# A change to a kernel

A Trainium2 kernel in raw Bass for eight cores. Each change is traced through the code before it is run; then its result is given, and at the end why.

## The inputs

From the reference program:

~~~python
kernel_name = 'mk_macaron_d1_jaxref_1024_40c268'
def setup_inputs(seed: int = 0):
    np.random.seed(seed)
    _w = jnp.asarray
    def _L0_attn_setup():
        import math
        import jax, jax.numpy as jnp
        import numpy as np
        D = 1024
        B, L = (4, 4096)
        def _linear(x, W, b):
            return jnp.einsum('bld,ed->ble', x, W) + b
        def _ma_k_activation(x, k=0.02):
            x = x / math.sqrt(x.shape[-1])
            return jax.nn.sigmoid(x * k)
        def _ma_q_activation(x):
            x = -x / math.sqrt(x.shape[-1])
            return -jnp.where(x >= 0, x, 0.02 * x)
        key = jax.random.key(seed)
        ks = jax.random.split(key, 9)
        s = 1.0 / math.sqrt(D)
        return {'x': jax.random.normal(ks[0], (B, L, D), dtype=jnp.float32), 'Wq1': jax.random.uniform(ks[1], (D, D), jnp.float32, -s, s), 'bq1': jax.random.uniform(ks[2], (D,), jnp.float32, -s, s), 'Wk1': jax.random.uniform(ks[3], (D, D), jnp.float32, -s, s), 'bk1': jax.random.uniform(ks[4], (D,), jnp.float32, -s, s), 'Wk2': jax.random.uniform(ks[5], (D, D), jnp.float32, -s, s), 'bk2': jax.random.uniform(ks[6], (D,), jnp.float32, -s, s), 'Wproj': jax.random.uniform(ks[7], (D, D), jnp.float32, -s, s), 'bproj': jax.random.uniform(ks[8], (D,), jnp.float32, -s, s)}
    _L0_attn_in = _L0_attn_setup()
    def _L0_ffn_setup():
        import jax, jax.numpy as jnp
        import numpy as np
        HIDDEN = 1024
        INNER = 4096
        def _weight_quant(w):
            scale = 1.0 / jnp.clip(jnp.mean(jnp.abs(w)), 1e-05)
            wq = jnp.clip(jnp.round(w * scale), -1.0, 1.0) / scale
            return w + jax.lax.stop_gradient(wq - w)
        def _act_quant(x):
            scale = 127.0 / jnp.clip(jnp.max(jnp.abs(x), axis=-1, keepdims=True), 1e-05)
            xq = jnp.clip(jnp.round(x * scale), -128.0, 127.0) / scale
            return x + jax.lax.stop_gradient(xq - x)
        def _bitlinear(x, w):
            return jnp.einsum('bsi,oi->bso', _act_quant(x), _weight_quant(w))
        key = jax.random.key(seed)
        k0, k1, k2, k3 = jax.random.split(key, 4)
        x = jax.random.normal(k0, (4, 2048, HIDDEN), dtype=jnp.float32)
        w_gate = jax.random.normal(k1, (INNER, HIDDEN), dtype=jnp.float32) / np.sqrt(HIDDEN)
        w_up = jax.random.normal(k2, (INNER, HIDDEN), dtype=jnp.float32) / np.sqrt(HIDDEN)
        w_down = jax.random.normal(k3, (HIDDEN, INNER), dtype=jnp.float32) / np.sqrt(INNER)
        return {'x': x, 'w_gate': w_gate, 'w_up': w_up, 'w_down': w_down}
    _L0_ffn_in = _L0_ffn_setup()
    _d = {
        "L0_attn_x": _L0_attn_in["x"],
        "L0_attn_Wq1": _L0_attn_in["Wq1"],
        "L0_attn_bq1": _L0_attn_in["bq1"],
        "L0_attn_Wk1": _L0_attn_in["Wk1"],
        "L0_attn_bk1": _L0_attn_in["bk1"],
        "L0_attn_Wk2": _L0_attn_in["Wk2"],
        "L0_attn_bk2": _L0_attn_in["bk2"],
        "L0_attn_Wproj": _L0_attn_in["Wproj"],
        "L0_attn_bproj": _L0_attn_in["bproj"],
        "L0_ffn_w_gate": _L0_ffn_in["w_gate"],
        "L0_ffn_w_up": _L0_ffn_in["w_up"],
        "L0_ffn_w_down": _L0_ffn_in["w_down"],
    }
    _x0 = _d["L0_attn_x"]
    _d["L0_attn_x"] = jax.random.normal(jax.random.fold_in(jax.random.key(seed), 1), (8, 4096, 1024), dtype=_x0.dtype)
    del _x0
    return _d
~~~

## The kernel

This version passes the check below. Parts that the changes do not touch are left out, as marked.

~~~python
import numpy as np
from contextlib import ExitStack
import concourse.bass as bass
import concourse.mybir as mybir
from concourse.bass_utils import run_bass_kernel_spmd
F32 = mybir.dt.float32
I32 = mybir.dt.int32
BF16 = mybir.dt.bfloat16
FP8 = mybir.dt.float8e4
AF = mybir.ActivationFunctionType
ALU = mybir.AluOpType
AXX = mybir.AxisListType.X
# ... lines 13 to 17 left out
D = 1024
# ... lines 19 to 22 left out
RING = (28, 36)
KB = 1024
# ... lines 25 to 34 left out
class Queue:
# ... lines 36 to 40 left out
    def wait_ge(self, sig, key):
        v = sig.value(key)
        if self.passed.get(sig, 0) >= v:
            return
        self.passed[sig] = v
        if self.open is not None:
            self.e.wait_ge(*self.open)
        self.open = (sig.h, v)
        if not self.attach:
            self.flush()
# ... lines 51 to 54 left out
    def run(self, ins):
        if self.open is not None:
            ins.wait_op(self.open[0], self.open[1], "sem-ge")
            self.open = None
        return ins
    def then_inc(self, ins, sig, key):
        self.run(ins).then_inc(sig.h, sig.step)
        sig.n += sig.step
        sig.now[key] = sig.n
# ... lines 64 to 148 left out
def emit(nc, st, L, counts):
    NC = L // CT
    NA = L // AT
# ... lines 152 to 163 left out
    bpr = nc.dram_tensor("bpr", [D], F32, kind="ExternalInput")
    x1_hbm = nc.dram_tensor("x1s", [L, D], F32, kind="Internal")
    tern_hbm = [nc.dram_tensor(f"tern{i}", [128, 32768], FP8, kind="Internal") for i in range(3)]
    wdf_hbm = nc.dram_tensor("wdf", [128, 57344], FP8, kind="Internal")
    src_of = [x_hbm, x1_hbm]
    dst_of = [x1_hbm, y_hbm]
    te, ve, se, ge, sy = nc.tensor, nc.vector, nc.scalar, nc.gpsimd, nc.sync
    T, V, S, G, Y = Queue(te, False), Queue(ve, True), Queue(se, True), Queue(ge, False), Queue(sy, False)
    def sig(name, step=1):
        return Signal(st, nc, name, counts, step)
    t_mean, t_dg, t_mx, t_spread, t_qx = sig("t_mean"), sig("t_dg"), sig("t_mx"), sig("t_spread"), sig("t_qx")
    t_gate, t_up, t_down = sig("t_gate"), sig("t_up"), sig("t_down")
    t_turn, t_proj, t_out = sig("t_turn"), sig("t_proj"), sig("t_out")
    v_small, v_bank7, v_gate, v_h, v_max = sig("v_small"), sig("v_bank7"), sig("v_gate"), sig("v_h"), sig("v_max")
    v_tq, v_evac, v_qx, v_tern = sig("v_tq"), sig("v_evac"), sig("v_qx"), sig("v_tern")
    v_kv, v_scank, v_scankv, v_mix, v_scan2 = sig("v_kv"), sig("v_scank"), sig("v_scankv"), sig("v_mix"), sig("v_scan2")
    s_out, v_comb = sig("s_out"), sig("v_comb")
    s_aq, s_sx, g_form, v_fm = sig("s_aq"), sig("s_sx"), sig("g_form"), sig("v_fm")
    t_seven = sig("t_seven")
    d_fm = [sig(f"d_fm{i}", 16) for i in range(3)]
    d_wdf = [sig(f"d_wdf{i}", 16) for i in range(4)]
    d_copy = [sig(f"d_cp{i}", 16) for i in range(3)]
    d_wd = [sig(f"d_wd{i}", 16) for i in range(4)]
    s_abs, s_mag, s_tern, s_xd, s_bank6 = sig("s_abs"), sig("s_mag"), sig("s_tern"), sig("s_xd"), sig("s_bank6")
    s_silu, s_habs, s_round = sig("s_silu"), sig("s_habs"), sig("s_round")
    s_norm, s_vb, s_k, s_q, s_k2, s_rec = (sig("s_norm"), sig("s_vb"), sig("s_k"), sig("s_q"), sig("s_k2"),
                                           sig("s_rec"))
# ... lines 191 to 197 stand in the diff
    d_add = [sig(f"d_add{i}", 16) for i in range(2)]
    d_slot = [sig(f"d_sl{i}", 16) for i in range(16)]
    d_keep = [sig(f"d_keep{i}", 16) for i in range(2)]
    d_w = [sig(f"d_w{i}", 16) for i in range(5)]
    d_xt = [sig(f"d_xt{i}", 16) for i in range(4)]
    d_rw = [sig(f"d_rw{i}", 16) for i in range(8)]
    def at(name, shape, dt, off):
        assert BASE + off + int(np.prod(shape[1:])) * mybir.dt.size(dt) <= 229344, name
        return nc.alloc_sbuf_tensor_at(name, shape, dt, offset=BASE + off)
    O_WG, O_WU, O_WD = 0, 32 * KB, 64 * KB
    WG = at("wg8", [128, 8, INNER], FP8, O_WG)
    WU = at("wu8", [128, 8, INNER], FP8, O_WU)
    WD = at("wd8", [128, 32, D], FP8, O_WD)
    O_H = 96 * KB
    hring = at("hring", [128, RING[0] * 2, CT], F32, O_H)
    hring2 = at("hring2", [128, RING[1] * 2, CT], F32, O_WD + 16 * KB)
    hs = [[h[:, 2 * i:2 * i + 2, :] for i in range(n)] for h, n in zip((hring, hring2), RING)]
    hq = [hring[:, 2 * i, :].bitcast(BF16).rearrange("p (a b) -> p a b", a=2) for i in range(RING[0])]
    hf = [hring2[:, 2 * i:2 * i + 2, :].rearrange("p a b -> p (a b)").bitcast(BF16) for i in range(RING[1])]
    WDF = [at(f"wdf{i}", [128, 4096], FP8, O_WD + i * 4096) for i in range(4)]
    o = O_H + RING[0] * 2048
    O_XR = o
    xr = [at(f"xr{i}", [128, D], F32, o + i * 4096) for i in range(2)]
    o += 8192
# ... lines 222 to 228 left out
    o += 4096
    s2b = [at(f"s2b{i}", [128, CT], F32, o + i * 1024) for i in range(2)]
    o += 2048
    O_KEEP = o
    xp = [at(f"xp{i}", [128, D], F32, o + i * 4096) for i in range(2)]
    o += 8192
    xd = at("xd", [128, D], F32, o)
    o += 4096
    qx = at("qx", [128, D], BF16, o)
    o += 2048
    aq = [at(f"aq{i}", [128, 8, CT], BF16, o + i * 4096) for i in range(2)]
    o += 8192
    O_AQ1 = o - 4096
    cgb = [at(f"cgb{i}", [128, CT], F32, o + i * 1024) for i in range(2)]
    o += 2048
    dg = at("dg", [128, 2, 128], F32, o)
    o += 1024
    ident = at("ident", [128, 128], F32, o)
    o += 512
    identb = at("identb", [128, 128], BF16, o)
    o += 256
    ones = at("ones", [128, 2, 128], F32, o)
    o += 1024
    sm = at("sm", [128, 320], F32, o)
# ... lines 253 to 262 stand in the diff
    c_2eps = sm[:, 1:2]
    c_nmag = sm[:, 2:3]
    wmean = [sm[:, 5 + 4 * m:6 + 4 * m] for m in range(3)]
    rsc = [sm[:, 6 + 4 * m:7 + 4 * m] for m in range(3)]
    cmb = [sm[:, 7 + 4 * m:8 + 4 * m] for m in range(3)]
    asum = [sm[:, 16 + 16 * m:32 + 16 * m] for m in range(3)]
    asr = sm[:, 64:65]
    stt_ = [sm[:, 66 + 12 * t:78 + 12 * t] for t in range(2)]
    mv = sm[:, 90:94].rearrange("p (t k) -> p t k", t=2)
    vep, yy, tt_, negm = sm[:, 94:96], sm[:, 96:98], sm[:, 98:100], sm[:, 100:102]
    cmax, pt1, rp = sm[:, 102:104], sm[:, 104:106], sm[:, 106:108]
    aqs, bqs, cgc = sm[:, 108:110], sm[:, 110:112], sm[:, 112:114]
    cus = [sm[:, 114 + 2 * i:116 + 2 * i] for i in range(2)]
    hm, hc, s2s = sm[:, 118:120], sm[:, 120:122], sm[:, 122:124]
    cdv = [sm[:, 124 + 2 * i:126 + 2 * i] for i in range(2)]
    bsb = sm[:, 128:152]
    kcc, kvc, s2c = sm[:, 152:160], sm[:, 160:168], sm[:, 168:176]
    oac, tqc = sm[:, 176:184], sm[:, 184:192]
    rs_tab = sm[:, 192:224]
    nm_tab = sm[:, 224:256]
    yst = [sm[:, 256 + 12 * t:268 + 12 * t] for t in range(2)]
    ymv = sm[:, 280:284].rearrange("p (t k) -> p t k", t=2)
    yve, yyy, ytt = sm[:, 284:286], sm[:, 286:288], sm[:, 288:290]
    ps = st.enter_context(nc.psum_tensor("ps", [128, 8, 512], F32))
    psb = ps[:, :, :].bitcast(BF16)
    def bank(b):
# ... lines 289 to 297 stand in the diff
    abs_scr = at("absscr", [128, 2048], BF16, O_XR + 8192)
    half = {}
    for k, off in ((15, O_XR), (10, O_H + 2 * 8192), (7, O_WD + 3 * 8192)):
        for i in range(2):
            half[k, i] = at(f"half{k}_{i}", [128, D], F32, off + i * 4096)
    d_half = {h: sig(f"d_hf{h[0]}_{h[1]}", 16) for h in half}
    wg_b = at("wgb", [128, 8, 2 * D], BF16, O_WG)
    wu_b = at("wub", [128, 8, 2 * D], BF16, O_WU)
    wk_t, wk2_t = wg_b[:, :, 0:D], wg_b[:, :, D:2 * D]
    wq_t, wp_t = wu_b[:, :, 0:D], wu_b[:, :, D:2 * D]
    OB = [at(f"ob{i}", [128, 8, AT], BF16, O_WD + i * 8192) for i in range(2)]
    OUT = [at(f"out{i}", [128, D], F32, O_WD + 16 * KB + i * 4096) for i in range(2)]
    OA = [at(f"oa{i}", [128, AT + 1], F32, O_XR + 16416 + i * 2080) for i in range(3)]
    KB_ = [at(f"kb{i}", [128, AT], F32, O_H + i * 2048) for i in range(3)]
    KV = [at(f"kv{i}", [128, AT], F32, O_H + 6144 + i * 2048) for i in range(3)]
    K2 = [at(f"kk{i}", [128, AT], F32, O_H + 12288 + i * 2048) for i in range(3)]
    EB = [at(f"eb{i}", [128, AT], F32, O_H + 18432 + 8224 + i * 2048) for i in range(2)]
    XNT = [at(f"xnt{i}", [128, 8, AT + 1], BF16, a) for i, a in enumerate((O_XR + 8192, O_H + 18432))]
    VBG = [at(f"vb{i}", [128, 4, AT], F32, a)
           for i, a in enumerate([O_H + (32 + 8 * i) * KB for i in range(3)] + [O_WD + 24 * KB])]
    TQ = [at(f"tqa{i}", [128, AT + 1], F32, a) for i, a in enumerate((O_XR, O_AQ1, O_XR + 4096))]
    XT = [at(f"xt{i}", [128, D], F32, O_KEEP + i * 4096) for i in range(4)]
    srcs = [wgt, wut, wdt]
    dsts = [WG, WU, WD]
    up_early = [(12, 4), (13, 5), (14, 6), (15, 7)]
# ... lines 323 to 335 left out
    def piece_src(m, j):
        if m < 2:
            ob, icg = divmod(j, 2)
            return bass.AP(srcs[m], icg * 4 * 128 * INNER + ob * 512,
                           [[INNER, 128], [128 * INNER, 4], [1, 512]])
        return bass.AP(srcs[m], j * 2 * 128 * D, [[D, 128], [128 * D, 2], [1, D]])
# ... lines 342 to 373 left out
                tern_done(q, 2, 5)
                q.wait_ge(v_tern, (2, "tile", 20))
                q.wait_ge(s_tern, (2, "tile", 21))
    FORMS = [(lambda j: j * 1536 + 1024, (0, 0), (1, 1), ALU.add),
             (lambda j: 24576 + j * 1024, (1, 0), (0, 0), ALU.subtract),
             (lambda j: 24576 + j * 1024 + 512, (0, 1), (1, 1), ALU.subtract),
             (lambda j: 40960 + j * 1024, (1, 0), (1, 1), ALU.add),
             (lambda j: 40960 + j * 1024 + 512, (0, 0), (0, 1), ALU.add)]
    def form_at(c, p):
        n = (c - 2) * NP + p
        return n // 2 if n >= 0 and n % 2 == 0 and n // 2 < 5 * NP else None
    def forms_saved(q):
        for i in range(3):
            q.wait_ge(d_fm[i], max(k for k in range(5 * NP) if k % 3 == i))
        for i in range(3):
            q.wait_ge(d_copy[i], 0)
    def down_bank(c, t2):
        return 0 if c == NC - 1 and t2 == 0 else 4
    def first_tq(q, s):
        if s == 1:
            q.wait_ge(t_up, (0, NC - 1, NP - 1))
        else:
            q.wait_ge(d_st[s // 2], (0, NC - 1, s // 2))
            q.wait_ge(v_small, ("ystat", NC - 1, s // 2, 1))
    def sync_program():
# ... lines 399 to 417 stand in the diff
            piece(1, j, k)
        for j, k in up_kept:
            if k >= 8:
                tern_done(Y, 0, k)
            else:
                Y.wait_ge(s_abs, (1, k + 8))
            piece(1, j, k)
        for j in range(16):
            tern_done(Y, 0, j)
        Y.then_inc(sy.dma_start(out=tern_hbm[0].ap(), in_=WG[:, :, :].rearrange("p a b -> p (a b)")), d_keep[0], 0)
        def again(j):
            if j in up_again:
                tern_done(Y, 1, j)
                piece(1, up_again[j], up_slot[j], (1, up_again[j], "again"))
        for j in range(4):
            again(j)
        def down_piece(i):
            j = dn_order[i]
            k = dn_slot[j]
            if i < 8:
                tern_done(Y, 1, {8: 6, 4: 12, 9: 7, 10: 8, 15: 11, 5: 13, 6: 14, 7: 15}[k])
            else:
                Y.wait_ge(s_abs, (2, dn_order[i - 8]))
            piece(2, j, k)
        def down_tile(n, before):
# ... lines 443 to 449 left out
            Y.then_inc(sy.dma_start(out=half[h][:, :], in_=wdt.ap()[n * 128:(n + 1) * 128, :]), d_half[h], n)
        for c in range(NC + 1):
            if c + 1 < NC:
                sync_prep(0, c + 1, only=0)
            for p in range(NP):
# ... lines 455 to 467 left out
                if c == 0:
# ... lines 469 to 474 left out
                    if p == 6:
                        for j in range(16):
                            tern_done(Y, 1, j)
                        Y.then_inc(sy.dma_start(out=tern_hbm[1].ap(), in_=WU[:, :, :].rearrange("p a b -> p (a b)")),
# ... lines 479 to 481 left out
                if c == 1 and p == 12:
                    for j in range(16):
                        tern_done(Y, 2, j)
                    for i in range(2):
                        Y.then_inc(sy.dma_start(out=wdf_hbm.ap()[:, 0:24576].rearrange("p (a b) -> p a b", a=16)
                                                [:, :, 512 * i:512 * i + 512],
                                                in_=WD[:, i:32:2, 512 * i:512 * i + 512]), d_copy[i], 0)
                    Y.then_inc(sy.dma_start(out=tern_hbm[2].ap(), in_=WD[:, :, :].rearrange("p a b -> p (a b)")),
                               d_copy[2], 0)
                if c == NC - 1 and p == 2:
                    for t4 in range(4):
                        sync_xt(0, t4)
                if c == NC and p == 9:
                    for t4 in range(4):
                        sync_xt(1, t4)
                k = form_at(*divmod(c * NP + p - 1, NP))
                if k is not None:
                    Y.wait_ge(v_fm, k)
                    o = FORMS[k % 5][0](k // 5)
                    Y.then_inc(sy.dma_start(out=wdf_hbm.ap()[:, o:o + 512], in_=fm[k % 3][:, :]), d_fm[k % 3], k)
# ... lines 502 to 536 left out
        for t2, hf_ in ((0, 0), (0, 1), (1, 0), (1, 1)):
            r0 = (NC - 1) * CT + t2 * 128
            Y.wait_ge(v_evac, (1, NC - 1, t2, hf_))
            Y.then_inc(sy.dma_start(out=y_hbm.ap()[r0:r0 + 128, hf_ * 512:hf_ * 512 + 512],
# ... lines 541 to 544 left out
    def sync_block(n):
# ... lines 546 to 550 left out
        Y.then_inc(sy.dma_start(out=WDF[n % 4][:, 0:w], in_=wdf_hbm.ap()[:, o:o + w]), d_wdf[n % 4], n)
    def sync_plain(i):
        Y.wait_ge(t_gate, (1, NC - 1, 4 * i + 3))
        Y.then_inc(sy.dma_start(out=WG[:, :, i * D:(i + 1) * D],
                                in_=tern_hbm[2].ap()[:, i * 8 * D:(i + 1) * 8 * D].rearrange("p (a b) -> p a b", a=8)),
                   d_wd[i], 0)
    def sync_prep(f, c, only=None):
        for t2 in range(2):
# ... lines 559 to 565 left out
            Y.then_inc(sy.dma_start(out=xp[t2][:, :], in_=src_of[f].ap()[r0:r0 + 128, :]), d_xp[t2], (f, c))
    def sync_resid(f, c):
        for t2 in range(2):
# ... lines 569 to 583 left out
            Y.then_inc(sy.dma_start(out=xr[t2][:, :], in_=src_of[f].ap()[r0:r0 + 128, :]), d_xr[t2], (f, c))
    def sync_store(f, c, t2):
        r0 = c * CT + t2 * 128
        Y.wait_ge(v_evac, (f, c, t2, 1) if f == 0 else (1, c, ("11", "22")[t2]))
        Y.then_inc(sy.dma_start(out=dst_of[f].ap()[r0:r0 + 128, :], in_=xr[t2][:, :]), d_st[t2], (f, c, t2))
# ... lines 589 to 594 left out
    def sync_xt(c, t4):
        ti = 4 * c + t4
# ... lines 597 to 600 left out
        else:
            Y.wait_ge(t_turn, (c - 1, 2 * t4 + 1))
        Y.wait_ge(d_st[ti % 2], (0, ti // 2, ti % 2))
        Y.then_inc(sy.dma_start(out=XT[t4][:, :], in_=x1_hbm.ap()[ti * 128:(ti + 1) * 128, :]), d_xt[t4], c)
    def sync_tern(m, q, dead):
        Y.wait_ge(*((t_out, (NA - 1, 7)) if dead is None else (t_proj, dead)))
        Y.wait_ge(d_keep[m], 0)
        Y.then_inc(sy.dma_start(out=(WG, WU)[m][:, :, q * D:(q + 1) * D],
# ... lines 609 to 623 left out
    def tensor_program():
# ... lines 625 to 633 left out
        def mean(m):
            T.wait_ge(v_small, ("asr", m))
            bank7(("mean", m))
            T.then_inc(te.matmul(out=ps[:, 7, 0:1], lhsT=ones[:, 0, :], rhs=asr, start=True, stop=True), t_mean, m)
        def spread(sig_, key):
            te.transpose(out=ps[:, 7, 0:128], in_=dg[:, 0, :], identity=ident[:, :])
            T.then_inc(te.transpose(out=ps[:, 7, 128:256], in_=dg[:, 1, :], identity=ident[:, :]), sig_, key)
        def prep(f, c, n):
# ... lines 642 to 645 left out
            if n in (12, 15):
# ... lines 647 to 649 left out
                for ic in range(8):
                    tp = te.transpose(out=psb[:, 6 if c == 0 else 6 + f, ic * 128:(ic + 1) * 128],
                                      in_=qx[:, ic * 128:(ic + 1) * 128], identity=identb[:, :])
                T.then_inc(tp, t_qx, (f, c, t2))
        def gate_up(f, c, p):
# ... lines 655 to 666 left out
            for t2 in range(2):
                i0 = (2 * p + t2) * 128
                for ic in range(8):
                    mm = te.matmul(out=ps[:, k, t2 * CT:(t2 + 1) * CT], lhsT=WG[:, ic, i0:i0 + 128],
# ... lines 671 to 681 left out
            for t2 in range(2):
                i0 = (2 * p + t2) * 128
                for ic in range(8):
                    mm = te.matmul(out=ps[:, 2 + k, t2 * CT:(t2 + 1) * CT], lhsT=WU[:, ic, i0:i0 + 128],
                                   rhs=aq[c % 2][:, ic, :], start=(ic == 0), stop=(ic == 7))
            T.then_inc(mm, t_up, (f, c, p))
        def down(c, t2, pr):
# ... lines 689 to 702 left out
            for i2 in range(2):
                for hf in range(2):
                    mm = te.matmul(out=bank(b + hf), lhsT=hq[sl][:, i2, t2 * 128:(t2 + 1) * 128],
                                   rhs=WD[:, 2 * pr + i2, hf * 512:(hf + 1) * 512],
                                   start=(pr == 0 and i2 == 0), stop=(pr == NP - 1 and i2 == 1))
            T.then_inc(mm, t_down, (0, c, t2, pr))
        def seven(c, b):
# ... lines 710 to 725 left out
            for pr in prs:
                h = hf[ring(1, c, pr)]
# ... lines 728 to 735 left out
                for bk, a, w in terms:
                    mm = te.matmul(out=bank(bk), lhsT=a, rhs=W[:, o + w:o + w + 512],
# ... lines 738 to 740 left out
        def plain(t2, hf_, pr):
# ... lines 742 to 745 left out
            for n in (2 * pr, 2 * pr + 1):
# ... lines 747 to 749 left out
                mm = te.matmul(out=bank(2 * t2 + hf_), lhsT=hf[ring(1, NC - 1, pr)][:, a:a + 128],
                               rhs=WG[:, n % 8, w:w + 512], start=(n == 0), stop=(n == 31))
            T.then_inc(mm, t_down, (1, t2, hf_, pr))
        def ffn(f):
            for c in range(NC + 1):
                for p in range(NP):
# ... lines 756 to 769 left out
                    if p == 0 and c > 0:
                        T.wait_ge(v_max, (f, c - 1, "all"))
                        bank7(("hm", f, c - 1))
                        te.transpose(out=ps[:, 7, 0:128], in_=mx[(c - 1) % 2][:, 0, 0:128], identity=ident[:, :])
                        T.then_inc(te.transpose(out=ps[:, 7, 128:256], in_=mx[(c - 1) % 2][:, 0, 128:256],
# ... lines 775 to 804 left out
        def turn(c, i):
            t4, h = divmod(i, 2)
            T.wait_ge(s_norm, (c, t4))
            bank6(("xnt", c, i))
            for k in range(4):
                tp = te.transpose(out=ps[:, 6, k * 128:(k + 1) * 128],
                                  in_=XT[t4][:, (4 * h + k) * 128:(4 * h + k + 1) * 128], identity=ident[:, :])
            T.then_inc(tp, t_turn, (c, i))
        def project(c, dc, wi):
            s = c * 8 + dc
            b = s % 2
            w, off = ((wk_t, 1), (wq_t, 1), (wk2_t, 0))[wi]
            if s >= 2:
                T.wait_ge((s_k, s_q, s_k2)[wi], s - 2)
            elif wi == 0:
                T.wait_ge(v_evac, (0, NC - 1, 0, s))
            elif wi == 1:
                T.wait_ge(v_h, (0, NC - 1, NP - 2 + s))
            else:
                T.wait_ge(v_evac, (0, NC - 1, 1, s))
            T.wait_ge(d_w[4 if wi == 2 and dc >= 4 else wi], 0)
            T.wait_ge(s_bank6, ("xnt", c, 7))
            if wi == 2:
                T.wait_ge(g_col, c)
            for kc in range(8):
                mm = te.matmul(out=bank(2 * wi + b), lhsT=w[:, kc, dc * 128:(dc + 1) * 128],
                               rhs=XNT[c % 2][:, kc, off:off + AT], start=(kc == 0), stop=(kc == 7))
            T.then_inc(mm, t_proj, (c, dc, wi))
        def out_proj(c, u, b):
            t4, hf = divmod(u, 2)
            if b == 7:
                bank7((c, u), s_out)
            elif u == 1:
                T.wait_ge(s_k2, NA * 8 - 2)
            elif u == 2:
                T.wait_ge(s_k2, NA * 8 - 1)
# ... lines 841 to 853 stand in the diff
        for n in range(16):
            prep(0, 0, n)
        ffn(0)
        units = attn_units()
        for s in range(NA * 8 + 1):
            c, dc = divmod(s, 8)
            if c < NA:
                for wi in range(3):
                    if s >= 2 or wi == 2:
                        project(c, dc, wi)
            if s in units:
                out_proj(*units[s], 7)
            if c + 1 < NA:
                for i in turns(c, dc):
                    turn(c + 1, i)
            if s >= NA * 8 - 8:
                for n in FIRST_PREP["T"][s - NA * 8 + 8]:
                    prep(1, 0, n)
        ffn(1)
    def vector_program():
        def small(ins, key):
            V.then_inc(ins, v_small, key)
        def newton(tag, var, vv, y, tmp, rounds):
            if 0 in rounds:
                small(ve.tensor_scalar(out=vv, in0=var, scalar1=EPS_LN, scalar2=None, op0=ALU.add), (tag, "v"))
                V.wait_ge(v_small, (tag, "v"))
                small(ve.tensor_scalar(out=smi[:, 0:2], in0=vv.bitcast(I32), scalar1=1, scalar2=None,
                                       op0=ALU.logical_shift_right), (tag, "i"))
                V.wait_ge(v_small, (tag, "i"))
                small(ve.tensor_scalar(out=y.bitcast(I32), in0=smi[:, 0:2], scalar1=-1.0, scalar2=float(0x5F3759DF),
                                       op0=ALU.mult, op1=ALU.add), (tag, "y", -1))
            for r in rounds:
                V.wait_ge(v_small, (tag, "y", r - 1))
                small(ve.tensor_tensor(out=tmp, in0=y, in1=y, op=ALU.mult), (tag, "a", r))
                V.wait_ge(v_small, (tag, "a", r))
                small(ve.scalar_tensor_tensor(out=tmp, in0=tmp, scalar=-0.5, in1=vv, op0=ALU.mult, op1=ALU.mult),
                      (tag, "b", r))
                V.wait_ge(v_small, (tag, "b", r))
                small(ve.scalar_tensor_tensor(out=y, in0=tmp, scalar=1.5, in1=y, op0=ALU.add, op1=ALU.mult),
                      (tag, "y", r))
        def mean(m):
            V.wait_ge(s_abs, (m, {0: 15, 1: 5, 2: 5}[m]))
            small(ve.reduce_sum(out=asr, in_=asum[m], axis=AXX), ("asr", m))
# ... lines 897 to 900 left out
            V.run(ve.reciprocal(out=rsc[m], in_=wmean[m]))
            small(ve.tensor_scalar(out=cmb[m], in0=wmean[m], scalar1=1.0 / (254.0 if m == 2 else 127.0),
                                   scalar2=None, op0=ALU.mult), ("cmb", m))
        def tern(m, key, dst, src, view, under):
            V.wait_ge(v_small, ("cmb", m))
            small(ve.tensor_scalar(out=src.bitcast(I32), in0=src, scalar1=rsc[m], scalar2=None, op0=ALU.mult),
# ... lines 907 to 920 left out
        def prep(f, c, n):
            tag = ("x", f, c)
            if n in (1, 2):
                t2 = n - 1
                V.wait_ge(d_xp[t2], (f, c))
                V.run(ve.bn_stats(out=stt_[t2][:, 0:6], in_=xp[t2][:, 0:512]))
                small(ve.bn_stats(out=stt_[t2][:, 6:12], in_=xp[t2][:, 512:1024]), (tag, "st", t2))
            if n == 3:
                for t2 in range(2):
                    V.wait_ge(v_small, (tag, "st", t2))
                    small(ve.bn_aggr(out=mv[:, t2, :], in_=stt_[t2]), (tag, "ag", t2))
                V.wait_ge(v_small, (tag, "ag", 1))
                small(ve.tensor_scalar(out=negm, in0=mv[:, :, 0], scalar1=-1.0, scalar2=None, op0=ALU.mult),
# ... lines 934 to 936 left out
            if n in (7, 9):
                t2 = (n - 7) // 2
                V.wait_ge(s_xd, (f, c, t2, "abs"))
                small(ve.reduce_max(out=cmax[:, t2:t2 + 1], in_=xd[:, :], axis=AXX), (tag, "mx", t2))
            if n == 10:
                V.wait_ge(v_small, (tag, "mx", 1))
                small(ve.tensor_tensor(out=pt1, in0=yy, in1=cmax, op=ALU.mult), (tag, "p0"))
                V.wait_ge(v_small, (tag, "p0"))
                small(ve.tensor_scalar(out=pt1, in0=pt1, scalar1=EPS_Q, scalar2=None, op0=ALU.max), (tag, "p1"))
                V.wait_ge(v_small, (tag, "p1"))
                small(ve.tensor_scalar(out=cgc, in0=pt1, scalar1=cmb[0], scalar2=None, op0=ALU.mult), (tag, "cgc"))
                small(ve.reciprocal(out=rp, in_=pt1), (tag, "rp"))
                small(ve.tensor_scalar(out=cus[c % 2], in0=pt1, scalar1=cmb[1], scalar2=None, op0=ALU.mult),
                      (tag, "cu"))
                V.wait_ge(v_small, (tag, "rp"))
                small(ve.scalar_tensor_tensor(out=aqs, in0=rp, scalar=127.0, in1=yy, op0=ALU.mult, op1=ALU.mult),
                      (tag, "aqs"))
                V.wait_ge(v_small, (tag, "aqs"))
                small(ve.tensor_tensor(out=bqs, in0=aqs, in1=negm, op=ALU.mult), (tag, "bqs"))
# ... lines 956 to 961 left out
                small(ve.tensor_tensor(out=dg[:, :, :], in0=ones[:, :, :],
# ... lines 963 to 968 left out
            if n in (11, 14):
# ... lines 970 to 975 left out
                V.then_inc(ve.tensor_scalar(out=qx[:, :], in0=xd[:, :], scalar1=MAGIC, scalar2=MAGIC,
                                            op0=ALU.add, op1=ALU.subtract), v_qx, (f, c, t2))
# ... lines 978 to 991 left out
        def gate_mul(f, c, p):
# ... lines 993 to 1003 left out
            V.then_inc(ve.tensor_tensor(out=pp[b][:, :, :], in0=two(bank(k)),
                                        in1=cgb[c % 2][:, :].unsqueeze(1).to_broadcast([128, 2, CT]), op=ALU.mult),
                       v_gate, (f, c, p))
        def up_mul(f, c, p):
# ... lines 1008 to 1036 left out
            V.then_inc(ve.tensor_tensor(out=hs[f][sl][:, :, :], in0=two(bank(2 + k)), in1=pp[b][:, :, :], op=ALU.mult),
# ... lines 1038 to 1043 left out
        def s2_scales(f, c):
# ... lines 1045 to 1048 left out
            small(ve.tensor_tensor(out=hm, in0=hm, in1=cus[c % 2], op=ALU.mult), (tag, 0))
            V.wait_ge(v_small, (tag, 0))
            small(ve.tensor_scalar(out=hm, in0=hm, scalar1=EPS_Q, scalar2=None, op0=ALU.max), (tag, 1))
            V.wait_ge(v_small, (tag, 1))
            small(ve.reciprocal(out=hc, in_=hm), (tag, 2))
            V.wait_ge(v_small, (tag, 2))
            small(ve.scalar_tensor_tensor(out=s2s, in0=hc, scalar=127.0, in1=cus[c % 2], op0=ALU.mult, op1=ALU.mult),
# ... lines 1056 to 1058 left out
            small(ve.tensor_tensor(out=dg[:, :, :], in0=ones[:, :, :],
# ... lines 1060 to 1078 left out
        def evac(f, c, t2):
            for hf in range(2):
# ... lines 1081 to 1083 left out
                V.then_inc(ve.scalar_tensor_tensor(out=xr[t2][:, hf * 512:(hf + 1) * 512], in0=bank(down_bank(c, t2) + hf),
                                                   scalar=cdv[c % 2][:, t2:t2 + 1],
                                                   in1=xr[t2][:, hf * 512:(hf + 1) * 512],
                                                   op0=ALU.mult, op1=ALU.add), v_evac, (f, c, t2, hf))
# ... lines 1088 to 1090 left out
        def row_stats(c, t2):
            V.wait_ge(v_evac, (0, c, t2, 1))
            V.run(ve.bn_stats(out=yst[t2][:, 0:6], in_=xr[t2][:, 0:512]))
            small(ve.bn_stats(out=yst[t2][:, 6:12], in_=xr[t2][:, 512:1024]), ("ystat", c, t2, 1))
        def row_factors(c, t2):
            V.wait_ge(v_small, ("ystat", c, t2, 1))
            small(ve.bn_aggr(out=ymv[:, t2, :], in_=yst[t2]), ("yag", c, t2))
            if t2 == 1:
# ... lines 1099 to 1101 left out
                V.run(ve.tensor_copy(out=rs_tab[:, 2 * c:2 * c + 2], in_=yyy))
                small(ve.scalar_tensor_tensor(out=nm_tab[:, 2 * c:2 * c + 2], in0=ymv[:, :, 0], scalar=-1.0,
# ... lines 1104 to 1113 left out
        def comb(f, c):
            V.wait_ge(t_seven, (c, 7))
            V.wait_ge(s_sx, (f, c))
            V.then_inc(ve.tensor_tensor(out=sX[:, :], in0=bank(5), in1=sX[:, :], op=ALU.add), v_comb, (f, c, "u"))
            V.wait_ge(v_comb, (f, c, "u"))
            V.then_inc(ve.tensor_tensor(out=pT[:, :], in0=bank(6), in1=sX[:, :], op=ALU.subtract),
                       v_comb, (f, c, "p"))
        def pre(f, c):
            V.wait_ge(v_small, ("cd", f, c))
            V.wait_ge(v_comb, (f, c, "p"))
            for t2 in range(2):
                V.wait_ge(d_xr[t2], (f, c))
                q = xr[t2][:, t2 * 512:(t2 + 1) * 512]
                V.then_inc(ve.scalar_tensor_tensor(out=q, in0=pT[:, :], scalar=cdv[c % 2][:, t2:t2 + 1], in1=q,
                                                   op0=ALU.mult, op1=ALU.add), v_evac, (f, c, ("p1", "p2")[t2]))
        def quarter(f, c, t2, hf_, key):
            q = xr[t2][:, hf_ * 512:(hf_ + 1) * 512]
            V.then_inc(ve.scalar_tensor_tensor(out=q, in0=bank(4 if hf_ else 5), scalar=cdv[c % 2][:, t2:t2 + 1],
                                               in1=q, op0=ALU.mult, op1=ALU.add), v_evac, (f, c, key))
# ... lines 1133 to 1141 left out
        def ffn(f):
            for c in range(NC + 1):
                for p in range(NP):
# ... lines 1145 to 1164 left out
                    if c > 0 and p == (11 if f == 0 and c == 1 else 4):
                        V.wait_ge(v_bank7, ("s2b", f, c - 1))
                        small(ve.tensor_scalar(out=cdv[(c - 1) % 2], in0=hm, scalar1=cmb[2], scalar2=None,
# ... lines 1168 to 1210 left out
            if f == 1:
                for t2, hf_ in ((0, 0), (0, 1), (1, 0), (1, 1)):
# ... lines 1213 to 1215 left out
                    V.then_inc(ve.scalar_tensor_tensor(out=q, in0=bank(2 * t2 + hf_),
                                                       scalar=cdv[(NC - 1) % 2][:, t2:t2 + 1], in1=q,
                                                       op0=ALU.mult, op1=ALU.add), v_evac, (1, NC - 1, t2, hf_))
        def sums(s, part):
# ... lines 1220 to 1231 left out
            if part == 1:
                if c > 0:
                    V.wait_ge(g_kcc, s - 8)
                V.then_inc(ve.tensor_tensor_scan(out=KB_[r][:, :], data0=KB_[r][:, :], data1=KB_[r][:, :],
                                                 initial=kcc[:, dc:dc + 1], op0=ALU.add, op1=ALU.bypass), v_scank, s)
            if part == 2:
# ... lines 1238 to 1240 left out
                V.then_inc(ve.tensor_tensor_scan(out=KV[r][:, :], data0=KV[r][:, :], data1=KV[r][:, :],
                                                 initial=kvc[:, dc:dc + 1], op0=ALU.add, op1=ALU.bypass), v_scankv, s)
        def mix(s, part):
# ... lines 1244 to 1251 left out
            if part == 1:
# ... lines 1253 to 1257 left out
                V.then_inc(ve.scalar_tensor_tensor(out=OA[r][:, 1:AT + 1], in0=TQ[r][:, 1:AT + 1], scalar=1.0,
                                                   in1=KV[r][:, :], op0=ALU.add, op1=ALU.mult), v_mix, (s, "oa"))
            if part == 2:
# ... lines 1261 to 1264 left out
                V.then_inc(ve.tensor_tensor(out=EB[e][:, :], in0=VB(s), in1=OA[r][:, 0:AT], op=ALU.subtract),
# ... lines 1266 to 1269 left out
            if part == 3:
                V.wait_ge(v_mix, (s, "e"))
                V.wait_ge(s_k2, s)
                V.then_inc(ve.scalar_tensor_tensor(out=K2[r][:, :], in0=K2[r][:, :], scalar=1.0, in1=EB[e][:, :],
                                                   op0=ALU.add, op1=ALU.mult), v_mix, (s, "k2"))
            if part == 4:
                V.wait_ge(v_mix, (s, "k2"))
                if c > 0:
                    V.wait_ge(g_s2c, s - 8)
                V.then_inc(ve.tensor_tensor_scan(out=K2[r][:, :], data0=K2[r][:, :], data1=K2[r][:, :],
                                                 initial=s2c[:, dc:dc + 1], op0=ALU.add, op1=ALU.bypass), v_scan2, s)
            if part == 5:
                V.wait_ge(v_scan2, s)
                V.wait_ge(g_tq0, s)
                V.then_inc(ve.scalar_tensor_tensor(out=EB[e][:, :], in0=TQ[r][:, 0:AT], scalar=1.0, in1=K2[r][:, :],
                                                   op0=ALU.add, op1=ALU.mult), v_mix, (s, "q2"))
            if part == 6:
                V.wait_ge(v_mix, (s, "q2"))
                if c >= 2:
                    V.wait_ge(t_out, (c - 2, 7))
                elif c == 0:
                    forms_saved(V)
                V.then_inc(ve.scalar_tensor_tensor(out=OB[c % 2][:, dc, :], in0=EB[e][:, :], scalar=K2SCALE / 4.0,
                                                   in1=OA[r][:, 1:AT + 1], op0=ALU.mult, op1=ALU.add),
                           v_mix, (s, "ob"))
        V.wait_ge(g_iota, 1)
# ... lines 1296 to 1302 stand in the diff
        small(ve.memset(tqc, -1.0), "const")
        V.wait_ge(d_b, 2)
# ... lines 1305 to 1320 stand in the diff
        for j in gate_order:
            piece(0, j, j)
        mean(1)
        for n in range(8, 16):
            prep(0, 0, n)
        for j in range(4):
            piece(1, j, up_slot[j])
        ffn(0)
        for s in range(NA * 8 + 1):
            c, dc = divmod(s, 8)
            live = c < NA
            if s > 0:
                mix(s - 1, 0)
            if live:
                sums(s, 0)
            if s > 0:
                mix(s - 1, 1)
            if live:
                sums(s, 1)
            if s == 1:
                evac(0, NC - 1, 1)
            if s > 0:
                mix(s - 1, 2)
            if s == 1:
                row_stats(NC - 1, 1)
# ... lines 1346 to 1359 left out
    def scalar_program():
        scratch = []
        def abs_piece(m, j, k, out):
            S.wait_ge(d_slot[k], (m, j))
            S.wait_ge(v_small, "const")
# ... lines 1365 to 1414 left out
        def ffn(f):
            for c in range(NC + 1):
                for p in range(NP):
# ... lines 1418 to 1432 left out
                    if f == 1 and step["comb"] is not None:
                        S.wait_ge(t_seven, (step["comb"], 7))
                        S.then_inc(se.copy(out=sX[:, :], in_=bank(4)), s_sx, (f, step["comb"]))
# ... lines 1436 to 1439 left out
                    for j in step["quant"]:
                        S.wait_ge(v_tq, (f, c - 1, j))
                        q = ring(f, c - 1, j)
                        S.then_inc(se.copy(out=hq[q][:, :, :] if f == 0 else two(hf[q][:, 0:512]), in_=tq[j % 2][:, :, :]),
# ... lines 1444 to 1469 left out
        def norm(c, t4):
            ti = 4 * c + t4
            S.wait_ge(d_xt[t4], c)
            S.wait_ge(v_small, ("tab", ti // 2))
            S.then_inc(se.activation(out=XT[t4][:, :], in_=XT[t4][:, :], func=AF.Identity,
                                     scale=rs_tab[:, ti:ti + 1], bias=nm_tab[:, ti:ti + 1]), s_norm, (c, t4))
        def turn(c, i):
            t4, h = divmod(i, 2)
# ... lines 1478 to 1487 left out
            quarter = bank(6).rearrange("p (a b) -> p a b", a=4)
            S.then_inc(se.copy(out=VBG[g][:, :, t4 * 128:(t4 + 1) * 128], in_=quarter), s_vb, (c, i))
# ... lines 1490 to 1497 left out
            S.then_inc(se.copy(out=XNT[c % 2][:, 4 * h:4 * h + 4, 1 + t4 * 128:129 + t4 * 128], in_=quarter),
                       s_bank6, ("xnt", c, i))
        def evac_k(s):
# ... lines 1501 to 1508 left out
            S.then_inc(se.activation(out=KB_[r][:, :], in_=bank(b), func=AF.Exp, bias=bsb[:, 8 + dc:9 + dc]), s_k, s)
        def evac_q(s):
# ... lines 1511 to 1518 left out
            S.then_inc(se.activation(out=TQ[r][:, 1:AT + 1], in_=bank(2 + b), func=AF.Tanh, scale=0.5,
                                     bias=bsb[:, dc:dc + 1]), s_q, s)
        def evac_k2(s):
# ... lines 1522 to 1528 left out
            S.then_inc(se.activation(out=K2[r][:, :], in_=bank(4 + b), func=AF.Tanh, scale=0.5 * K2SCALE,
                                     bias=bsb[:, 16 + dc:17 + dc]), s_k2, s)
        def out_copy(c, u, b):
            t4, hf_ = divmod(u, 2)
            ti = 4 * c + t4
            S.wait_ge(t_out, (c, u))
            if ti >= 2:
                S.wait_ge(d_add[ti % 2], ti - 2)
            else:
                forms_saved(S)
            S.then_inc(se.copy(out=OUT[ti % 2][:, hf_ * 512:(hf_ + 1) * 512], in_=bank(b)), s_out, (c, u))
# ... lines 1540 to 1593 left out
    def gpsimd_program():
        def w_load(i, c0, c1, done):
            w, src = ((wk_t, wk1t), (wq_t, wq1t), (wk2_t, wk2t), (wp_t, wpt))[i]
            G.then_inc(ge.dma_start(out=w[:, :, c0:c1], in_=bass.AP(src, c0, [[D, 128], [128 * D, 8], [1, c1 - c0]])),
                       d_w[done], 0)
        def col(c):
            if c == 0:
                G.wait_ge(t_mx, (0, NC - 1))
                G.then_inc(ge.memset(XNT[0][:, :, 0:1], 0.0), g_col, 0)
            else:
# ... lines 1604 to 1608 left out
                G.then_inc(ge.tensor_copy(out=XNT[c % 2][:, :, 0:1], in_=XNT[(c - 1) % 2][:, :, AT:AT + 1]), g_col, c)
        G.run(ge.iota(iop[:, :], [[0, 128]], channel_multiplier=1, allow_small_or_imprecise_dtypes=True))
        G.then_inc(ge.iota(iof[:, :], [[1, 128]], channel_multiplier=0, allow_small_or_imprecise_dtypes=True),
                   g_iota, 1)
        def form(c, j):
            h = hf[ring(1, c, j)]
            G.wait_ge(s_round, (1, c, j))
            G.then_inc(ge.tensor_tensor(out=h[:, 512:768], in0=h[:, 0:256], in1=h[:, 256:512], op=ALU.add),
                       g_form, (c, j, "sums"))
            G.run(ge.tensor_tensor(out=h[:, 768:896], in0=h[:, 0:128], in1=h[:, 384:512], op=ALU.add))
            G.wait_ge(g_form, (c, j, "sums"))
            ends = h[:, 0:512].rearrange("p (a b) -> p a b", a=4)[:, 0:4:3, :]
            G.then_inc(ge.tensor_tensor(out=two(h[:, 128:384]), in0=two(h[:, 128:384]), in1=ends, op=ALU.subtract),
                       g_form, (c, j))
        G.wait_ge(d_keep[0], 0)
        G.wait_ge(d_keep[1], 0)
        G.wait_ge(t_gate, (0, NC - 1, 7))
        w_load(0, 0, D, 0)
        G.wait_ge(t_up, (0, NC - 1, 7))
        w_load(1, 0, D, 1)
        G.wait_ge(t_gate, (0, NC - 1, 11))
        w_load(2, 0, D // 2, 2)
        G.wait_ge(t_gate, (0, NC - 1, NP - 1))
        w_load(2, D // 2, D, 4)
        G.wait_ge(t_up, (0, NC - 1, NP - 1))
        w_load(3, 0, D, 3)
        def add_out(c, u):
            t4, hf_ = divmod(u, 2)
# ... lines 1637 to 1644 stand in the diff
            c, dc = divmod(s, 8)
            r = s % 3
            if c < NA:
                if s >= 3:
                    G.wait_ge(v_mix, (s - 3, "q2"))
                else:
                    first_tq(G, s)
                if c > 0:
                    G.wait_ge(g_tqc, s - 8)
                G.then_inc(ge.tensor_copy(out=TQ[r][:, 0:1], in_=tqc[:, dc:dc + 1]), g_tq0, s)
                G.wait_ge(s_q, s)
                G.wait_ge(g_tq0, s)
                G.then_inc(ge.tensor_copy(out=tqc[:, dc:dc + 1], in_=TQ[r][:, AT:AT + 1]), g_tqc, s)
            if s > 0:
                q = s - 1
                qd, qr = q % 8, q % 3
                if q >= 3:
                    G.wait_ge(v_mix, (q - 3, "ob"))
                else:
                    G.wait_ge(s_round, (0, NC - 1, NP - 1))
                    G.wait_ge(v_tq, (0, NC - 1, NP - 1))
                if q >= 8:
                    G.wait_ge(g_oac, q - 8)
                G.then_inc(ge.tensor_copy(out=OA[qr][:, 0:1], in_=oac[:, qd:qd + 1]), g_oa0, q)
                G.wait_ge(v_mix, (q, "oa"))
                G.wait_ge(g_oa0, q)
                G.then_inc(ge.tensor_copy(out=oac[:, qd:qd + 1], in_=OA[qr][:, AT:AT + 1]), g_oac, q)
            if c < NA:
                G.wait_ge(v_scank, s)
                G.then_inc(ge.tensor_copy(out=kcc[:, dc:dc + 1], in_=KB_[r][:, AT - 1:AT]), g_kcc, s)
                G.wait_ge(v_scankv, s)
                G.then_inc(ge.tensor_copy(out=kvc[:, dc:dc + 1], in_=KV[r][:, AT - 1:AT]), g_kvc, s)
            if s > 0:
                q = s - 1
                G.wait_ge(v_scan2, q)
# ... lines 1680 to 1685 stand in the diff
            add_out(NA - 1, u)
        for c in range(1, NC):
            for p in range(NP):
                for j in plans[1][c, p]["quant"]:
                    form(c - 1, j)
    sync_program()
    tensor_program()
    vector_program()
    scalar_program()
    gpsimd_program()
def build_nc(L=4096):
    counts = {}
    for _ in range(2):
        nc = bass.Bass("TRN2", target_bir_lowering=False)
        with ExitStack() as st:
            emit(nc, st, L, counts)
    return nc
def kernel(**inp):
    def f32c(a):
        return np.ascontiguousarray(np.asarray(a, dtype=np.float32))
    x = f32c(inp["L0_attn_x"])
    B, L, _ = x.shape
    wT = {
        "wq1t": f32c(np.asarray(inp["L0_attn_Wq1"]).T),
        "wk1t": f32c(np.asarray(inp["L0_attn_Wk1"]).T),
# ... lines 1711 to 1718 left out
        "bpr": f32c(inp["L0_attn_bproj"]),
# ... lines 1720 to 1725 left out
~~~

## The check

Each version is built for the chip and then run in the instruction-level simulator with its race detector on. The run must end, and the outputs must be finite and agree with the reference within bounds. A version can fail by a data race, a semaphore race, a deadlock, NaN or inf, wrong values, a read of memory that it has not written, or a refusal by the build. The simulator fills memory that was never written with NaN and refuses most reads of bytes that still belong to an earlier tile.

## Change 1, to the kernel above

~~~diff
--- before.py
+++ after.py
@@ -191,7 +191,8 @@
     g_iota, g_col, g_tq0, g_tqc, g_kcc, g_kvc = (sig("g_iota"), sig("g_col"), sig("g_tq0"), sig("g_tqc"),
                                                  sig("g_kcc"), sig("g_kvc"))
     g_oa0, g_oac, g_s2c = sig("g_oa0"), sig("g_oac"), sig("g_s2c")
-    d_b, d_bp = sig("d_b", 16), sig("d_bp", 16)
+    d_b = sig("d_b", 16)
+    d_bias = [sig(f"d_bias{i}", 16) for i in range(8)]
     d_xp = [sig(f"d_xp{i}", 16) for i in range(2)]
     d_xr = [sig(f"d_xr{i}", 16) for i in range(2)]
     d_st = [sig(f"d_st{i}", 16) for i in range(2)]
@@ -253,10 +254,6 @@
     o += 1280
     smi = at("smi", [128, 8], I32, o)
     o += 32
-    bp3 = at("bp3", [3, D], BF16, o)
-    o += 2048
-    on3 = at("on3", [3, 128], BF16, o)
-    o += 256
     fm = [at(f"fm{i}", [128, 512], FP8, o + i * 512) for i in range(3)]
     o += 1536
     assert BASE + o <= 229344, o
@@ -289,9 +286,6 @@
         return ps[:, b, :]
     iop = at("iop", [128, 128], F32, O_XR)
     iof = at("iof", [128, 128], F32, O_XR + 512)
-    brow = at("brow", [1, D], F32, O_XR + 1024)
-    brem = at("brem", [1, D], F32, O_XR + 1024 + 4096)
-    bh = [at(f"bh{i}", [1, D], BF16, O_H + i * 2048) for i in range(3)]
     slot_off = ([O_WU + i * 8192 for i in range(4)] + [O_WD + i * 8192 for i in range(4)]
                 + [O_H + i * 8192 for i in range(7)] + [O_XR])
     slots = [at(f"stg{i}", [128, 2048], F32, a) for i, a in enumerate(slot_off)]
@@ -399,19 +393,12 @@
         for i, b in enumerate((bq1, bk1, bk2)):
             Y.then_inc(sy.dma_start(out=bsb[:, 8 * i:8 * i + 8], in_=b.ap().rearrange("(j p) -> p j", p=128),
                                     allow_slow_non_contiguous=True), d_b, i)
-        Y.then_inc(sy.dma_start(out=brow[:, :], in_=bpr.ap()[None, :]), d_bp, "row")
-        Y.wait_ge(v_small, "bh")
-        for i in range(3):
-            Y.then_inc(sy.dma_start(out=bp3[i:i + 1, :], in_=bh[i][:, :]), d_bp, i)
         sync_prep(0, 0)
         def piece(m, j, k, key=None):
             Y.then_inc(sy.dma_start(out=shaped(slots[k][:, :], m), in_=piece_src(m, j)), d_slot[k], key or (m, j))
         for j in range(16):
-            if j == 8:
-                Y.wait_ge(d_bp, 2)
             if j == 15:
                 Y.wait_ge(v_small, "iofree")
-                Y.wait_ge(v_small, "bh")
             piece(0, j, j)
         for j, k in up_early:
             tern_done(Y, 0, k)
@@ -841,13 +828,10 @@
             else:
                 T.wait_ge(s_out, (c, u - 3))
             T.wait_ge(d_w[3], 0)
-            T.wait_ge(d_bp, 2)
-            T.wait_ge(v_small, "const")
             T.wait_ge(v_mix, (c * 8 + 7, "ob"))
-            te.matmul(out=bank(b), lhsT=on3[:, :], rhs=bp3[:, hf * 512:(hf + 1) * 512], start=True, stop=False)
             for kc in range(8):
                 mm = te.matmul(out=bank(b), lhsT=OB[c % 2][:, kc, t4 * 128:(t4 + 1) * 128],
-                               rhs=wp_t[:, kc, hf * 512:(hf + 1) * 512], start=False, stop=(kc == 7))
+                               rhs=wp_t[:, kc, hf * 512:(hf + 1) * 512], start=(kc == 0), stop=(kc == 7))
             T.then_inc(mm, t_out, (c, u))
         mean(0)
         mean(1)
@@ -1296,7 +1280,6 @@
         V.run(ve.tensor_tensor(out=ident[:, :], in0=iop[:, :], in1=iof[:, :], op=ALU.is_equal))
         small(ve.tensor_tensor(out=identb[:, :], in0=iop[:, :], in1=iof[:, :], op=ALU.is_equal), "iofree")
         V.run(ve.memset(ones[:, :, :], 1.0))
-        V.run(ve.memset(on3[:, :], 1.0))
         V.run(ve.memset(c_2eps, 2 * EPS_KC))
         V.run(ve.memset(c_nmag, -MAGIC))
         V.run(ve.memset(sm[:, 152:184], 0.0))
@@ -1305,16 +1288,6 @@
         V.run(ve.tensor_scalar(out=bsb[:, 0:8], in0=bsb[:, 0:8], scalar1=0.5, scalar2=None, op0=ALU.mult))
         small(ve.tensor_scalar(out=bsb[:, 16:24], in0=bsb[:, 16:24], scalar1=0.5 * K2SCALE, scalar2=None,
                                op0=ALU.mult), "bias")
-        V.wait_ge(d_bp, "row")
-        small(ve.tensor_copy(out=bh[0][:, :], in_=brow[:, :]), "bh0")
-        V.wait_ge(v_small, "bh0")
-        small(ve.tensor_tensor(out=brem[:, :], in0=brow[:, :], in1=bh[0][:, :], op=ALU.subtract), "brem")
-        V.wait_ge(v_small, "brem")
-        small(ve.tensor_copy(out=bh[1][:, :], in_=brem[:, :]), "bh1")
-        V.wait_ge(v_small, "bh1")
-        small(ve.tensor_tensor(out=brow[:, :], in0=brem[:, :], in1=bh[1][:, :], op=ALU.subtract), "brow")
-        V.wait_ge(v_small, "brow")
-        small(ve.tensor_copy(out=bh[2][:, :], in_=brow[:, :]), "bh")
         for n in range(1, 8):
             prep(0, 0, n)
         mean(0)
@@ -1637,8 +1610,14 @@
             ti = 4 * c + t4
             if hf_ == 1:
                 G.wait_ge(s_out, (c, u))
+                G.wait_ge(d_bias[c % 2 * 4 + t4], c)
                 G.then_inc(ge.dma_start(out=x1_hbm.ap()[ti * 128:(ti + 1) * 128, :], in_=OUT[ti % 2][:, :],
                                         accum_op=ALU.add), d_add[ti % 2], ti)
+        def add_bias(c, t4):
+            ti = 4 * c + t4
+            G.wait_ge(d_xt[t4], c)
+            G.then_inc(ge.dma_start(out=x1_hbm.ap()[ti * 128:(ti + 1) * 128, :], in_=bass.AP(bpr, 0, [[0, 128], [1, D]]),
+                                    accum_op=ALU.add), d_bias[c % 2 * 4 + t4], c)
         col(0)
         units = attn_units()
         for s in range(NA * 8 + 1):
@@ -1680,6 +1659,8 @@
                 G.then_inc(ge.tensor_copy(out=s2c[:, q % 8:q % 8 + 1], in_=K2[q % 3][:, AT - 1:AT]), g_s2c, q)
             if s in units:
                 add_out(*units[s])
+            if c < NA and dc % 2 == 0:
+                add_bias(c, dc // 2)
             if c + 1 < NA and dc == 3:
                 col(c + 1)
         for u in range(8):
~~~

### Trace

1. The diff, hunk by hunk.
 - Signals: `d_bp` goes and `d_bias` arrives, eight DMA signals.
 - SBUF: `bp3` (2048 bytes) and `on3` (256) go, so `fm` moves down 2304 bytes.
 - `brow`, `brem` (O_XR) and `bh` (O_H) go.
 - Sync queue: the bias loads and their waits before slots 8 and 15 go.
 - `out_proj`: the bias matmul and two waits go; `start` moves to kc == 0.
 - Vector: the `on3` memset and the bias split chain go.
 - GpSimd: `add_out` gains a wait, `add_bias` is new, and it is called at even `dc`.

2. Signals. Adding up the visible names gives about 120 before the change, `d_half` included, and seven more after it. The Trainium skill gives 256 hardware semaphores on the core, of which some are reserved; about 127 should fit even allowing for some in the unprinted lines.

3. SBUF. Only `fm` follows the removed tiles; it shrinks the total, and the closing assert gets easier. `fm` is FP8, so its element size sets no limit on its start. No printed tile is placed by a constant beyond `sm`; the overlays use O_WG, O_WU, O_XR, O_H, O_WD, O_KEEP and O_AQ1, all set earlier.

4. Startup staging. Slot 8 is at O_H, where `bh` lay; slot 15 is at O_XR, holding `iop` and `iof` in its first 1024 bytes. Could `piece(0, 15, 15)` overwrite `iof` too soon? `Y.wait_ge(v_small, "iofree")` stays. The increment sits on the `identb` compare, the last reader printed. The `ident` compare is earlier on Vector, whose queue the Trainium skill calls strict FIFO. `brow` and `brem` have no accesses left, so the "bh" wait guarded nothing else printed.

5. Vector. The chain stood between the "bias" op and `for n in range(1, 8): prep(0, 0, n)`. `prep` waits on `d_xp`, not on the chain. Keys in `v_small` are recounted by the two-pass build, so removing five increments shifts no constant. `const` remains as the `tqc` memset.

6. `out_proj`. The removed `const` wait guarded `on3`; `d_bp` guarded `bp3`. Operands left are `OB` (wait `v_mix` "ob") and `wp_t` (wait `d_w[3]`), both retained. Accumulation: kc = 0 has start True, kc = 1..7 False, kc = 7 stop. The first matmul clears the bank's written bits and overwrites; the others add over the same 128 x 512 output. No partial sum from an earlier unit remains. The bank-release waits above are unchanged.

7. New DMA operands. Destination: 128 rows of `x1_hbm`, each element once. Source: `bass.AP(bpr, 0, [[0, 128], [1, D]])`, 128 repeats of 1024 floats, in bounds. The dtype is F32 on both sides and the issuer is GpSimd, which the Trainium skill requires for accumulation; a source may repeat. `bpr` is an external input, written before the start. The tensor-handle form of `bass.AP` matches `w_load`.

8. Does the bias reach the norm input of its own rows? `add_bias(c, t4)` first does `G.wait_ge(d_xt[t4], c)`, and `sync_xt` reads rows ti = 4c + t4 under exactly that signal. So the read has landed. The store that wrote the rows precedes, since Y waits `d_st[ti % 2]` before the load. For c = 0, t4 = 0: rows 0..127. For c = 3, t4 = 2: ti = 14, rows 1792..1919. Last, c = 7, t4 = 3: ti = 31, rows 3968..4095. All 32 tiles are covered once because dc = 0, 2, 4, 6 give t4 = 0..3.

9. Could two accumulates collide? The Trainium skill warns that an accumulate reads its destination and writes later, with nothing holding the bytes. `add_out` now does `G.wait_ge(d_bias[c % 2 * 4 + t4], c)` before its own accumulate to the same rows. For u = 1, c = 0 it waits `d_bias[0]` at 16; for u = 7, c = 7 it waits `d_bias[7]` at 64 (c = 1, 3, 5, 7). The full 16 per DMA is demanded. Different tiles touch disjoint rows.

10. Could `d_bias[k]` have two DMAs in flight, making a wait ambiguous? Index 0 is used for c = 0 at s = 0 and for c = 2 at s = 16. The wait for c = 0 lies in `add_out(0, 1)`. The unit table is in unprinted lines. However, Vector's "ob" write for s = 16 (in loop step 17) waits `t_out (0, 7)`, so chunk 0's units finish on TensorE about step 16, and u = 1 comes earlier than u = 7. In step 16 GpSimd calls `add_out` before `add_bias`. The wait then precedes the next issue. For index 3, `add_bias(2, 3)` comes at s = 22, later still. The exact placement of units is not shown, but the two-chunk rotation fits it.

11. The wait on `d_xt`. The load for c + 1 may already be issued when GpSimd reaches the wait for c. Can c + 1 satisfy it in place of c? Y issues load c + 1 only after `t_turn (c, 2 * t4 + 1)`, which follows `s_norm (c, t4)`, which follows Scalar's wait on load c. Load c has therefore reached its full count first; the threshold 16(c + 1) is met by load c alone.

12. Deadlock. GpSimd now waits for `d_xt` at s = 8c + 2·t4. Load 0 is issued in `ffn(0)` at chunk NC - 1, p = 2, and load 1 at c == NC, p = 9. TensorE turns chunk c + 1 during chunk c, so load c is over before step 8c. The wait in `add_out` names a DMA issued earlier on the same queue, for c < NA, with nothing behind it.

13. Later readers. FFN 1 reads `x1_hbm` through `sync_prep` and `sync_resid`; their gates are in unprinted lines. They had to cover the `add_out` accumulate, and that is issued only after `d_bias` is full. Its completion therefore implies the bias write.

14. Values: x1 plus bias plus projection, once each, in fp32. The old split of the bias into three bf16 parts gave the same sum to rounding.

15. Weighing: no step produced a fault. The riskiest new access is the accumulate on `x1_hbm`; `G.wait_ge(d_xt[t4], c)` closes it against the read and `G.wait_ge(d_bias[c % 2 * 4 + t4], c)` against the second accumulate. Remaining doubt is the unprinted unit table and builder rules for a DRAM-to-DRAM accumulate. The forecast is a pass.

Verdict before the run: it passes the check (chance of passing: 86 in 100).

### Result

The version passed the check.

## Why change 1 passed

A near version failed with a semaphore race:

~~~text
SemaphoreRace: Pool (I-36987) waits for semaphore $170 d_bias0 >= 16, which can be met by Pool (I-36825) (incremented it to 16) and also by Pool (I-36953) (incremented it to 32): on hardware the wait may pass after either.
~~~

From that version to this one:

~~~diff
--- before.py
+++ after.py
@@ -193,5 +193,5 @@
     g_oa0, g_oac, g_s2c = sig("g_oa0"), sig("g_oac"), sig("g_s2c")
     d_b = sig("d_b", 16)
-    d_bias = [sig(f"d_bias{i}", 16) for i in range(4)]
+    d_bias = [sig(f"d_bias{i}", 16) for i in range(8)]
     d_xp = [sig(f"d_xp{i}", 16) for i in range(2)]
     d_xr = [sig(f"d_xr{i}", 16) for i in range(2)]
@@ -1611,5 +1611,5 @@
             if hf_ == 1:
                 G.wait_ge(s_out, (c, u))
-                G.wait_ge(d_bias[t4], c)
+                G.wait_ge(d_bias[c % 2 * 4 + t4], c)
                 G.then_inc(ge.dma_start(out=x1_hbm.ap()[ti * 128:(ti + 1) * 128, :], in_=OUT[ti % 2][:, :],
                                         accum_op=ALU.add), d_add[ti % 2], ti)
@@ -1618,5 +1618,5 @@
             G.wait_ge(d_xt[t4], c)
             G.then_inc(ge.dma_start(out=x1_hbm.ap()[ti * 128:(ti + 1) * 128, :], in_=bass.AP(bpr, 0, [[0, 128], [1, D]]),
-                                    accum_op=ALU.add), d_bias[t4], c)
+                                    accum_op=ALU.add), d_bias[c % 2 * 4 + t4], c)
         col(0)
         units = attn_units()
~~~

The weak place is the reuse of one bias semaphore by a later chunk. With one semaphore per `t4`, `add_bias(1, 0)` can be issued before `add_out` of chunk 0 has waited for `d_bias0 >= 16`. Both accumulates increment the same semaphore and nothing makes the second start after that wait or after the first one's increments. The near version's message shows exactly this: the Pool wait for `d_bias0 >= 16` can be met by the increment to 16 and also by the one to 32. The Trainium skill's DMA page gives the hardware reason: with two DMAs in flight on one semaphore, early engine completions of the second can fill the count of the first.

The index `c % 2 * 4 + t4` puts chunks c and c + 1 on different semaphores. The next user of `d_bias[0]` is chunk 2, at s = 16, by which point the chunk 0 wait has likely been passed in GpSimd's program order; the table of `attn_units()` that fixes this is left out.

On the data side, `G.wait_ge(d_xt[t4], c)` holds the bias accumulate until the norm's load has landed, and `G.wait_ge(d_bias[c % 2 * 4 + t4], c)` holds the second accumulate on the same rows.

The trace in hindsight. Steps 8, 9 and 10 decided it; step 10 asked the question on which the near version failed. Step 12 is loose in one phrase: "Load 0 is issued in `ffn(0)` at chunk NC - 1, p = 2, and load 1 at c == NC, p = 9" is right, but "a DMA issued earlier on the same queue, for c < NA, with nothing behind it" is unclear: it holds if it means that the DMA, once issued, waits for nothing more, and not if it means that no Pool work follows it. The wait ends either way, since that DMA is already issued. Step 10 rests on the left-out unit table, and step 13 on left-out gates of `sync_prep` and `sync_resid`. The result settles the doubts about that table and the DRAM-to-DRAM accumulate for the checker; a chip was not run.

To carry over. When a DMA is added with a completion semaphore that several rounds share, check that each wait is passed, or the increments that it counts have been made, before the next DMA on that semaphore is issued, and if neither is ensured, that the next DMA counts on another semaphore.
